# A change to a kernel

A Trainium2 kernel in raw Bass. Each change is traced through the code before it is run; then its result is given, and at the end why.

## The inputs

The reference program's inputs, by name, type and shape:

~~~text
L0_attn_x: float32 [1, 2048, 128]
L0_attn_q_w: float32 [128, 128]
L0_attn_k_w: float32 [128, 128]
L0_attn_v_w: float32 [128, 128]
L0_attn_o_w: float32 [128, 128]
L0_attn_o_b: float32 [128]
L0_attn_unity_scale: float32 []
L0_ffn_W_exp: float32 [128, 512]
L0_ffn_b_exp: float32 [512]
L0_ffn_up_weights: float32 [9, 256, 2, 2]
L0_ffn_up_bias: float32 [512]
L0_ffn_down_weights: float32 [9, 256, 2, 2]
L0_ffn_W_con: float32 [512, 128]
L0_ffn_b_con: float32 [128]
L0_ffn_down_bias: float32 [128]
~~~

## The kernel

This version passes the check below. Parts that the changes do not touch are left out, as marked.

~~~python
from contextlib import ExitStack
import math
import numpy as np
import concourse.bass as bass
from concourse import mybir
F32 = mybir.dt.float32
I32 = mybir.dt.int32
BF16 = mybir.dt.bfloat16
ACT = mybir.ActivationFunctionType
ALU = mybir.AluOpType
AX = mybir.AxisListType
P = 128
S = 2048
NT = S // P
QB = 512
NB = S // QB
TB = QB // P
HID = 512
NC = HID // P
STAGES = 9
NH = 16
D = 8
G = 4
NG = NH // G
STRIDE = 4
LOCAL = 8
KEYS = S // STRIDE
NCH = KEYS // P
PARTS = 3
PROD = PARTS * PARTS * D
ROWS = PROD + PARTS
UPN = NC * (2 ** STAGES // NC - 2)
MIX = 2 * NC
NEAR = 2 * MIX + UPN
SLOT_LOADS = PARTS + 3
W = 64
WIN = 3 * (W + 2 * LOCAL) // 4
WSTEP = 3 * W // 4
PADK = 3 * LOCAL // 4
LK = 3 * S // 4 + 32
TK = 3 * P // 4
BW = (TB - 1) * TK + P
VC = 32
V1 = D + 1
VSW = 3 * V1
VLW = 2 * V1
XLW = 3 * S // 4 + 16
BIG = -1.0e30
EPS = 1e-5
SAFE = 68.0
CUBE = math.sqrt(0.375)
SC = 2 * QB
NSTEP = 9
def program(nc, x, q_w, k_w, v_w, o_w, o_b, unity, w_exp_t, b_exp, up_near, up_far, up_b, dn_w, w_con, b_con, dn_b,
# ... lines 55 to 58 left out
    with ctx:
        def sb(name, shape, dt=F32):
            return ctx.enter_context(nc.sbuf_tensor(name, shape, dt))
        def sem(name):
            return ctx.enter_context(nc.semaphore(name))
        q_st = nc.dram_tensor("q_parts", [NB, PARTS, PARTS, P, QB], BF16, kind="Internal").ap()
        ks_st = nc.dram_tensor("k_strided_parts", [NCH, PARTS, P, P], BF16, kind="Internal").ap()
        kl_st = nc.dram_tensor("k_local_parts", [PARTS, P, LK], BF16, kind="Internal").ap()
        m_st = nc.dram_tensor("neg_max_by_query", [PARTS, NB, NH * TB, P], BF16, kind="Internal").ap()
        X = sb("resid", [P, NT, P])
        XN = sb("xnorm", [P, 2, TB, P])
        XT = sb("xnorm_t", [P, QB])
        GH = sb("gelu_h", [P, NC, QB])
        UPW = sb("up_folded", [P, HID])
        PRO = sb("prologue_or_parts", [P, 6 * QB])
        WUP = PRO[:, 0:NEAR]
        WDN = PRO[:, NEAR:2 * NEAR]
        WT = PRO[:, 2 * NEAR:2 * NEAR + HID].rearrange("p (c d) -> p c d", c=NC)
        FAR = PRO[:, 2 * NEAR + HID:2 * NEAR + 3 * HID].rearrange("p (i n) -> p i n", i=2)
        SEL = PRO[:, 2 * NEAR + 3 * HID:2 * NEAR + 3 * HID + 2 * P].rearrange("p (i k) -> p i k", i=2)
        DNW = sb("down_folded", [P, NC, P])
        WCON = sb("w_con_sb", [P, NC, P])
        ARENA = sb("probs_all", [P, 10 * SC])
        BEX = sb("b_exp_sb", [P, NC])
        UBC = sb("up_bias_sb", [P, NC])
        BUP = sb("bias_up", [P, NC])
        KUP = sb("up_mix", [P, NC, NC])
        KU = sb("up_mixed", [P, NC, NC])
        XB = sb("minus_mean_rstd", [P, TB])
        YB = sb("ffn_bias", [P, 2, P])
        OBB = sb("o_bias", [P, P])
        STAT = sb("stats", [P, NT, 6])
        MV = sb("mean_var", [P, NT, 2])
        VE = sb("var_eps", [P, NT])
        RS = sb("rstd", [P, NT])
        ID = sb("ident_sb", [P, P])
        IDB = sb("identb_sb", [P, P], BF16)
        MK = sb("mask_k_sb", [P, TB + 2, W])
        MQ = sb("mask_q_sb", [P, NT, WIN], BF16)
        QW = sb("q_w_sb", [P, P])
        KW = sb("k_w_sb", [P, P])
        VW = sb("v_w_sb", [P, P])
        OW = sb("o_w_sb", [P, P])
        UN = sb("unity_sb", [P, 1])
        SG = sb("sigm", [P, 4])
        QK = [ARENA[:, o:o + 2 * QB] for o in (12 * QB, 18 * QB)]
        QKR = ARENA[:, 16 * QB:18 * QB]
        LASTP = sb("last_parts", [P, 3 * QB])
        QKP = [t[:, o:o + 3 * QB].bitcast(BF16).rearrange("p (i s) -> p i s", i=PARTS) for t, o in ((PRO, 0), (PRO, 3 * QB), (PRO, 0), (LASTP, 0))]
        SOF, LOF = QB, QB + P
        VS = sb("v_strided", [P, NCH, NH * VSW + VC - VLW])
        VL = sb("v_local", [P, NT, NH * VLW + VC - VLW])
        ZB = sb("zerosb", [P, LK - PADK - 3 * S // 4], BF16)
        XN2 = sb("xnorm2", [P, TB, P])
        XT2 = sb("xnorm2_t", [P, QB])
        XTS = sb("xnorm2_t_strided", [P, NB, P])
        XTL = sb("xnorm2_t_local", [P, XLW])
        RSN = sb("rstd_tmp", [P, NT])
        BM = sb("head_mask_sb", [P, 2, P])
        BQ = sb("bound_queries", [P, P])
        BG = sb("grams", [P, 2, P])
        BG2 = sb("grams_squared", [P, 2, P])
        BG4 = sb("fourth_squares", [P, 2, P])
        BR = sb("bound_sums", [P, 2])
        BT = sb("bound_traces", [P, 2])
        BP = sb("bound_product", [P, 1])
        BF = sb("bound_kept", [P, 1])
        BO = sb("minus_one", [P, 1])
        BC = sb("bound_count", [1, 1])
        FLAG = sb("bounded", [1, 1], mybir.dt.int32)
        KS = sb("k_strided", [ROWS, NCH, NH, P], BF16)
        QS = sb("q_slots", [ROWS, NG, G, QB], BF16)
        KL = sb("k_local", [ROWS, NG, G, BW], BF16)
        PE_ = ARENA[:, 0:8 * SC].rearrange("p (a h c q) -> p a h c q", a=2, h=G, c=2)
        PL = ARENA[:, 8 * SC:9 * SC].rearrange("p (h t q) -> p h t q", h=G, t=TB)
        OS = sb("o_sb", [P, QB // 2])
        RD = sb("rden", [P, 2, G, 2])
        CT = sb("ctx_rows", [P, TB, P])
        CTT = sb("ctx_t", [P, QB])
        MXS = sb("max_strided", [P, NH, TB])
        MXL = sb("max_local", [P, NH, TB])
        MX = sb("neg_max", [P, NH, TB])
        MT = sb("neg_max_t", [NH * TB, P])
        MR = sb("neg_max_rest", [NH * TB, P])
        MP = sb("neg_max_parts", [NH * TB, PARTS, P], BF16)
        PS = ctx.enter_context(nc.psum_tensor("ps", [P, 8, 512], F32))
# ... lines 145 to 150 left out
        v_zero = sem("v_zero")
        v_ones = sem("v_ones")
        ld_c = sem("ld_c")
        ld_b = sem("ld_b")
# ... lines 155 to 170 left out
        fold_step = sem("fold_step")
        wc_far = sem("wc_far")
        sev_sb = sem("sev_sb")
        wc_mix = sem("wc_mix")
        xb_ready = sem("xb_ready")
        table = sem("table")
        ln_step = sem("ln_step")
        xn_ready = sem("xn_ready")
        xt_ps = sem("xt_ps")
        xt_ready = sem("xt_ready")
        h_ps = sem("h_ps")
        g_ready = sem("g_ready")
        y_ps = sem("y_ps")
        y_half = sem("y_half")
        y_first = sem("y_first")
        y_done = sem("y_done")
        r_ready = sem("r_ready")
        x_out = sem("x_out")
        qx_ready = sem("qx_ready")
        qt_ps = sem("qt_ps")
        qt_ready = sem("qt_ready")
        qkv_ps = sem("qkv_ps")
        qk_ready = sem("qk_ready")
        v_ready = sem("v_ready")
        split = sem("split")
        ks_out = [sem(f"ks_out{b}") for b in range(NB)]
        kl_out = [sem(f"kl_out{b}") for b in range(NB)]
        q_out = [sem(f"q_out{b}") for b in range(NB)]
        pl_ready = sem("pl_ready")
        sig = sem("sig")
        ld_ks = [sem(f"ld_ks{b}") for b in range(NB)]
        ld_mq = sem("ld_mq")
        one_set = sem("one_set")
        bq_ready = sem("bq_ready")
        bd_ps = sem("bd_ps")
        bd_act = sem("bd_act")
        bd_step = sem("bd_step")
        flag_set = sem("flag_set")
        mx_ps = sem("mx_ps")
        mx_red = sem("mx_red")
        mx_step = sem("mx_step")
        mt_ps = sem("mt_ps")
        mt_step = sem("mt_step")
        mx_out = sem("mx_out")
        ld_q = [sem(f"ld_q{g}") for g in range(NG)]
        s_ps = sem("s_ps")
        p_ready = sem("p_ready")
        pv_done = sem("pv_done")
        o_ps = sem("o_ps")
# ... lines 220 to 231 left out
        obias_added = sem("obias_added")
        def levels(n, at):
            out, size = [], n
            while size <= NC * HID:
                out.append(ARENA[:, at:at + size])
                at += size
                size *= 2
            return out
        UPB = [WUP[:, 2 * MIX:2 * MIX + 2 * NC]] + levels(4 * NC, 0)[:STAGES - 3]
        DNB = [WDN[:, 2 * MIX:2 * MIX + 2 * NC]] + levels(4 * NC, 2 * HID)[:STAGES - 3]
        UP7, UP7S, UP8 = ARENA[:, 2048:3072], ARENA[:, 3072:3584], ARENA[:, 3584:4608]
        SEVENS = ARENA[:, 7680:8704]
        CON8, CON4, CONM, CONS = ARENA[:, 4608:5632], ARENA[:, 5632:6144], ARENA[:, 6144:7168], ARENA[:, 7168:7680]
        def pairs_of(b):
            return range(max(0, TB * b - 1), TB * b + TB - (b < NB - 1))
        last_splits = [(NB - 2, 0), (NB - 1, 0), (NB - 2, 1), (NB - 2, 2), (NB - 1, 1), (NB - 1, 2)]
        def split_seen(b, part):
            return 4 * b + 4 if b < NB - 2 else 4 * (NB - 2) + 4 * last_splits.index((b, part)) + 4
        def hidden(b):
            return GH if b % 2 == 0 or b < NB else ARENA[:, 0:NC * QB].rearrange("p (c q) -> p c q", c=NC)
        def down_bank(b, t):
            return PS[:, 0, :] if b % NB == NB - 1 and t < 2 else PS[:, 5, :]
        block = ctx.enter_context(nc.Block())
        @block.sync
        def _(sp):
# ... lines 257 to 263 left out
            sp.dma_start(KW[:, :], k_w).then_inc(ld_c, 16)
            sp.dma_start(VW[:, :], v_w).then_inc(ld_c, 16)
            sp.dma_start(OW[:, :], o_w).then_inc(ld_c, 16)
            sp.dma_start(YB[:, 0, :], b_con.partition_broadcast(P)).then_inc(ld_c, 16)
# ... lines 268 to 280 left out
            def write_strided(b):
                sp.wait_ge(split, split_seen(b, 0))
                sp.dma_start(ks_st[b].rearrange("j p k -> p j k"), QKP[b][:, :, SOF:LOF]).then_inc(ks_out[b], 16)
            def load_strided(b):
                sp.wait_ge(ks_out[b], 16)
                for i in range(PARTS):
                    sp.dma_start(KS[i * PARTS * D:(i + 1) * PARTS * D, b, :, :].rearrange("r h k -> r (h k)"),
                                 ks_st[b].rearrange("j (d h) k -> (j d) (h k)", h=NH)).then_inc(ld_ks[b], 16)
            def write_local(b):
                sp.wait_ge(split, split_seen(b, 1))
                sp.dma_start(kl_st[:, :, PADK + 3 * P * b:PADK + 3 * P * (b + 1)].rearrange("j p k -> p j k"),
                             QKP[b][:, :, LOF:2 * QB]).then_inc(kl_out[b], 16)
            def write_q(b):
                sp.wait_ge(split, split_seen(b, 2))
                for j in range(PARTS):
                    sp.dma_start(q_st[b, :, j].rearrange("i p s -> p i s"), QKP[b][:, :, 0:QB]).then_inc(q_out[b], 16)
            def load_q(it, g, done):
                src = q_st[it].rearrange("i j (d h) s -> (i j d) h s", h=NH)[:, G * g:G * (g + 1), :]
                sp.dma_start(QS[0:PROD, g, :, :], src).then_inc(done, 16)
            def load_k(it, g, done):
                keys = kl_st.rearrange("j (d h) s -> (j d) h s", h=NH)[:, G * g:G * (g + 1), it * 3 * P:it * 3 * P + BW]
                for i in range(PARTS):
                    sp.dma_start(KL[i * PARTS * D:(i + 1) * PARTS * D, g, :, :], keys).then_inc(done, 16)
            def load_max(it, g, done):
                sp.dma_start(QS[PROD:ROWS, g, :, :],
                             m_st[:, it, G * g * TB:(G * g + G) * TB, :].rearrange("i (h t) c -> i h (t c)", h=G)
                             ).then_inc(done, 16)
            def load_ones(it, g):
                hs = slice(G * g, G * g + G)
                sp.dma_start(KL[PROD:ROWS, g, :, :], ones_l[:, hs, it * 3 * P:it * 3 * P + BW]).then_inc(ld_q[g], 16)
# ... lines 311 to 381 left out
        def _(pool):
# ... lines 383 to 386 left out
            pool.memset(VS[:, :, :], 0.0).then_inc(v_zero, 1)
            pool.memset(VL[:, :, :], 0.0).then_inc(v_zero, 1)
            pool.wait_ge(v_zero, 2)
            pool.memset(VS[:, :, 0:NH * VSW].rearrange("p c (h k) -> p c h k", h=NH)[:, :, :, V1 + D:V1 + D + 1], 1.0).then_inc(v_ones, 1)
            for r in range(2):
                pool.wait_ge(v_ones, r + 1)
                pool.memset(VL[r * W:(r + 1) * W, :, 0:NH * VLW].rearrange("p t (h k) -> p t h k", h=NH)[:, :, :, r * V1 + D:r * V1 + D + 1],
                            1.0).then_inc(v_ones, 1)
        @block.tensor
        def _(pe):
            def transpose_block(b):
                if b:
                    pe.wait_ge(xt_ready, b)
                for t in range(TB):
                    pe.wait_ge(xn_ready, TB * b + t + 1)
                    mm = pe.transpose(PS[:, 0, t * P:(t + 1) * P], XN[:, b % 2, t, :], ID[:, :])
                mm.then_inc(xt_ps, 1)
            def ffn_up(b, chunks=range(NC)):
# ... lines 405 to 407 left out
                for c in chunks:
# ... lines 409 to 412 left out
                    if 2 <= b < NB and c == 2:
                        pe.wait_ge(v_ready, 3 * (b - 1))
                    if b % NB:
                        pe.wait_ge(g_ready, NC * (b - 1) + c + 1)
                    pe.matmul(PS[:, 1 + c, :], UPW[:, c * P:(c + 1) * P], XT[:, :], start=True, stop=True).then_inc(h_ps, 1)
            def keep_warm(bank, n):
                for _ in range(n):
                    pe.matmul(PS[:, bank, :], WT[:, 0, :], WT[:, :, :].rearrange("p c d -> p (c d)"), start=True, stop=True)
            def spread(r, i):
                bank = ((3, 3), (2, 2), (6, 7), (4, 5))[r][i]
                return pe.matmul(PS[:, bank, :], SEL[32 * r:32 * r + 1, i, :], FAR[32 * r:32 * r + 1, i, :],
                                 start=(r > 1 or i == 0), stop=(r > 1 or i == 1), skip_group_check=True)
            pe.wait_ge(ld_uf, 16 * 2)
            for r in range(NC):
# ... lines 427 to 433 left out
            for c in range(NC):
                mm = pe.matmul(PS[:, 1, c * P:(c + 1) * P], WT[:, c, :], UPB[STAGES - 3][:, c * P:(c + 1) * P], start=True, stop=True)
            mm.then_inc(upw_ps, 1)
            pe.wait_ge(ld_id, 16)
            transpose_block(0)
            pe.wait_ge(ld_bx, 16 * 2)
            for j in range(NC):
                mm = pe.matmul(PS[:, 3, j:j + 1], UPB[STAGES - 3][:, j * P:(j + 1) * P], BEX[:, j:j + 1], start=True, stop=True)
            mm.then_inc(bup_ps, 1)
            pe.wait_ge(sev_sb, 1)
# ... lines 444 to 447 left out
            for j in range(NC):
                mm = pe.matmul(PS[:, 7, j * P:(j + 1) * P], DNB[-1][:, j * P:(j + 1) * P], CONS[:, j * P:(j + 1) * P], start=True, stop=True)
            mm.then_inc(dnw_ps, 1)
            def ffn_down(b):
                if b == 0:
                    pe.wait_ge(dnw_sb, 1)
                pe.wait_ge(g_ready, NC * (b + 1))
                last = b % NB == NB - 1
                if b % NB and not last:
                    pe.wait_ge(y_done, b)
                for t in range(TB):
                    if last and t == 2:
                        if b < NB:
                            count_kept()
# ... lines 462 to 464 left out
                                       start=(c == 0), stop=(c == NC - 1))
                    if t == 1 and b % NB == NB - 1:
                        mm.then_inc(y_half, 1)
                mm.then_inc(y_ps, 1)
            def turn_rows(b):
                if b:
                    pe.wait_ge(qt_ready, b)
                for t in range(TB):
                    pe.wait_ge(qx_ready, TB * b + t + 1)
                    natural = PS[:, 6, :].rearrange("p (a t r q) -> p a r t q", a=2, t=2, r=2)[:, t // 2, t % 2]
                    mm = pe.transpose(natural, XN2[:, t, :], ID[:, :])
                mm.then_inc(qt_ps, 1)
            def keys_queries(b):
                if b:
                    pe.wait_ge(qk_ready, 3 * b)
                    pe.wait_ge(v_ready, 3 * b)
                pe.wait_ge(qt_ready, b + 1)
                by_stride = XT2[:, :].rearrange("p (a r) -> p a r", r=STRIDE)
                strided = PS[:, 2, 0:P] if b < NB - 1 else PS[:, 0, 0:P]
                pe.matmul(strided, KW[:, :], by_stride[:, :, 0], start=True, stop=True).then_inc(qkv_ps, 1)
                pe.matmul(PS[:, 1, :], QW[:, :], XT2[:, :], start=True, stop=True).then_inc(qkv_ps, 1)
                pe.matmul(PS[:, 2, P:QB].rearrange("p (a r) -> p a r", r=STRIDE - 1), KW[:, :], by_stride[:, :, 1:STRIDE],
                          start=True, stop=True).then_inc(qkv_ps, 1)
            def block_values(b, first, end):
                bank = 3 if b < NB - 1 else 6
                if first == 0:
                    pe.wait_ge(xtl_zero, 2)
                    pe.wait_ge(g_ready, NC * min(b + 2, NB))
                    pe.wait_ge(qtr_ready, b + 1)
                    mm = pe.matmul(PS[:, bank, 0:P], XTS[:, b, :], VW[:, :], start=True, stop=True)
                for n, t in list(enumerate(pairs_of(b), 1))[first:end]:
                    for r in range(2):
                        mm = pe.matmul(PS[r * W:(r + 1) * W, bank + n // TB, n % TB * P:(n % TB + 1) * P],
                                       XTL[:, (2 * t + r) * WSTEP:(2 * t + r) * WSTEP + W], VW[:, :], start=True, stop=True)
                if end is None:
                    mm.then_inc(qkv_ps, 1)
            def gram():
                pe.wait_ge(bq_ready, 1)
                pe.wait_ge(ld_c, 16 * 11)
                pe.matmul(PS[:, 7, 0:P], BQ[:, :], BQ[:, :], start=True, stop=True)
                pe.matmul(PS[:, 7, P:2 * P], KW[:, :], KW[:, :], start=True, stop=True).then_inc(bd_ps, 1)
            def gram_squared():
                pe.wait_ge(bd_step, 1)
                pe.matmul(PS[:, 7, 2 * P:3 * P], BG[:, 0, :], BG[:, 0, :], start=True, stop=True)
                pe.matmul(PS[:, 7, 3 * P:4 * P], BG[:, 1, :], BG[:, 1, :], start=True, stop=True).then_inc(bd_ps, 1)
            def gram_fourth():
                pe.wait_ge(bd_act, 1)
                pe.matmul(PS[:, 7, 0:P], BG2[:, 0, :], BG2[:, 0, :], start=True, stop=True)
                pe.matmul(PS[:, 7, P:2 * P], BG2[:, 1, :], BG2[:, 1, :], start=True, stop=True).then_inc(bd_ps, 1)
            def traces():
                pe.wait_ge(bd_step, 2)
                pe.matmul(PS[:, 7, 2 * P:2 * P + 2], BM[:, 1, :], BR[:, :], start=True, stop=True).then_inc(bd_ps, 1)
            def count_kept():
                pe.wait_ge(one_set, 1)
                pe.wait_ge(bd_step, 5)
                pe.matmul(PS[0:1, 7, 0:1], BF[:, :], BO[:, :], start=True, stop=True).then_inc(bd_ps, 1)
            def keep_clock(bank, n):
                for _ in range(n):
                    pe.matmul(PS[:, bank, :], UPW[:, 0:P], XT[:, :], start=True, stop=True)
            for b in range(NB + 1):
                if 0 < b < NB:
# ... lines 526 to 557 left out
            with nc.body("pe_large_bound", valid_engines=[pe.engine]):
# ... lines 559 to 561 left out
                for it in range(NB):
                    pe.wait_ge(ld_mq, 16 * (PARTS + 1) * NG * (it + 1))
                    for t in range(TB):
                        for j in range(NG + 1):
# ... lines 566 to 571 left out
                            if j < NG:
                                for h in range(G):
                                    mm = pe.matmul(PS[:, half + h, :], QS[0:PROD, j, h, t * P:(t + 1) * P],
                                                   KS[0:PROD, :, G * j + h, :], start=True, stop=True)
                            else:
                                for c in range(2):
                                    pe.matmul(PS[:, half + c, 0:8 * WIN], IDB[:, :],
                                              MQ[:, TB * it + t:TB * it + t + 1, :].to_broadcast([P, 8, WIN]),
                                              start=True, stop=False, skip_group_check=True)
                                    for h in range(8):
                                        hh = 8 * c + h
                                        for w in range(2):
                                            q0 = t * P + w * W
                                            k0 = (2 * t + w) * WSTEP
                                            mm = pe.matmul(PS[w * W:(w + 1) * W, half + c, h * WIN:(h + 1) * WIN],
                                                           QS[0:PROD, hh // G, hh % G, q0:q0 + W],
                                                           KL[0:PROD, hh // G, hh % G, k0:k0 + WIN],
                                                           start=False, stop=(h == 7), skip_group_check=True)
                            mm.then_inc(mx_ps, 1)
                    pe.wait_ge(mx_step, 2 * (it + 1))
                    pe.transpose(PS[0:NH * TB, 0, 0:P], MX[:, :, :].rearrange("p h t -> p (h t)"), ID[:, :]).then_inc(mt_ps, 1)
                pe.wait_ge(mt_step, 5 * NB)
                pe.wait_ge(mx_red, 5 * TB * NB)
# ... lines 595 to 597 left out
            def scores(it, g, s):
# ... lines 599 to 602 left out
                if s < 8:
                    ch, m = s // 2, s % 2
                    for i in range(2):
                        h = 2 * m + i
                        mm = pe.matmul(PS[:, b0 + i, :], KS[:, ch, G * g + h, :], QS[:, g, h, :],
                                       start=True, stop=True)
                else:
                    for h in range(G):
                        for t in range(TB):
                            for r in range(2):
                                w = 2 * t + r
                                mm = pe.matmul(PS[r * W:(r + 1) * W, b0 + h // 2, (h % 2 * TB + t) * W:(h % 2 * TB + t + 1) * W],
                                               KL[:, g, h, w * WSTEP:w * WSTEP + W], QS[:, g, h, w * W:(w + 1) * W], start=True, stop=True)
                mm.then_inc(s_ps, 1)
            def values(it, g, ch):
                n = NG * it + g
                pe.wait_ge(p_ready, NSTEP * n + 2 * ch + 2)
                if ch == 0 and n >= 2:
                    pe.wait_ge(o_ctx, 2 * (n - 1))
                if ch == 0 and it and g == 1:
                    pe.wait_ge(x2_done, it)
                for r in range(2):
                    for h in range(G):
                        at = VSW * (G * g + h) + V1 * (1 - r)
                        probs = PE_[:, ch // 2, h, ch % 2, :].rearrange("p (t r q) -> p r t q", t=TB, r=2)[:, r]
                        mm = pe.matmul(PS[VC * h:VC * (h + 1), 6 + n % 2, 0:QB // 2], VS[:, ch, at:at + VC], probs,
                                       start=(ch == 0 and r == 0), stop=False, skip_group_check=True)
                mm.then_inc(pv_done, 1)
            def values_local(it, g):
                n = NG * it + g
                pe.wait_ge(pl_ready, n + 1)
                for t in range(TB):
                    for h in range(G):
                        at = VLW * (G * g + h)
                        mm = pe.matmul(PS[VC * h:VC * (h + 1), 6 + n % 2, t * W:(t + 1) * W], VL[:, TB * it + t, at:at + VC],
                                       PL[:, h, t, :], start=False, stop=True, skip_group_check=True)
                mm.then_inc(o_ps, 1)
            def turn(it, g):
                n = NG * it + g
                pe.wait_ge(o_sb, n + 1)
                for t in range(2):
                    mm = pe.transpose(PS[:, 6 + n % 2, QB // 2 + t * P:QB // 2 + (t + 1) * P], OS[:, t * P:(t + 1) * P], ID[:, :])
                mm.then_inc(ot_ps, 1)
            def ctx_turn(it):
                pe.wait_ge(o_ctx, 2 * NG * (it + 1))
                for t in range(TB):
                    mm = pe.transpose(PS[:, 7, t * P:(t + 1) * P], CT[:, t, :], ID[:, :])
                mm.then_inc(ct_ps, 1)
            def project(it):
                pe.wait_ge(ct_sb, it + 1)
                for t in range(TB):
                    mm = pe.matmul(PS[:, 7, t * P:(t + 1) * P], CTT[:, t * P:(t + 1) * P], OW[:, :], start=True, stop=True)
                mm.then_inc(op_ps, 1)
            for it in range(NB):
                for g in range(NG):
                    before = (it, g - 1) if g else (it - 1, NG - 1) if it else None
                    pe.wait_ge(ld_q[g], 16 * SLOT_LOADS * (it + 1))
                    for s in range(NSTEP):
                        if it == 0 and g == 0 and s < 8 and s % 2 == 0:
                            pe.wait_ge(ld_ks[s // 2], 16 * PARTS)
                        if it == 0 and g == 0 and s < 2:
                            pe.wait_ge(qk_ready, 3 * NB - 1 + s)
                        scores(it, g, s)
                        if it == 0 and g == 0 and s == 2:
                            block_values(NB - 1, 0, None)
                        if it == 0 and g == 0 and s == 3:
                            pe.wait_ge(v_ready, 3 * NB)
                        if before and s == 1:
                            values(*before, 3)
                        if before and s == 3:
                            values_local(*before)
                        if s in (3, 5, 7):
                            values(it, g, s // 2 - 1)
                        if before and s == (8 if g else 5):
                            turn(*before)
                        if s == 7 and it and g == 0:
                            ctx_turn(it - 1)
                        if s == 0 and it and g == 1:
                            project(it - 1)
            values(NB - 1, NG - 1, 3)
            values_local(NB - 1, NG - 1)
            transpose_block(NB)
            turn(NB - 1, NG - 1)
            ffn_up(NB)
            ctx_turn(NB - 1)
            transpose_block(NB + 1)
            project(NB - 1)
            for b in range(NB + 1, 2 * NB):
                ffn_up(b)
                if b < 2 * NB - 1:
                    transpose_block(b + 1)
                ffn_down(b - 1)
            ffn_down(2 * NB - 1)
        @block.scalar
        def _(act):
# ... lines 698 to 703 left out
            def operand(b):
                act.wait_ge(xt_ps, b + 1)
                if b:
                    act.wait_ge(h_ps, NC * b)
                act.activation(XT[:, :], PS[:, 0, :], ACT.Copy).then_inc(xt_ready, 1)
            def gelu(b):
                for c in range(NC):
                    act.wait_ge(h_ps, NC * b + c + 1)
                    if b and c == 0:
                        act.wait_ge(y_ps, b if b <= NB else b - 1)
                    if b == 0 and c == 0:
                        act.wait_ge(bup_set, 1)
                    act.activation(hidden(b)[:, c, :], PS[:, 1 + c, :], ACT.Gelu, bias=BUP[:, c:c + 1]).then_inc(g_ready, 1)
            def turned(b):
                xs = PS[:, 6, :].rearrange("p (a r) -> p a r", r=STRIDE)
                act.activation(XTS[:, b, :], xs[:, :, 0], ACT.Copy).then_inc(qtr_part, 1)
                act.activation(XTL[:, PADK + 3 * P * b:PADK + 3 * P * (b + 1)].rearrange("p (a r) -> p a r", r=STRIDE - 1), xs[:, :, 1:STRIDE],
                               ACT.Copy).then_inc(qtr_ready, 1)
            def qkv(b):
                q, sk, lk = QK[b % 2][:, 0:QB], QK[b % 2][:, SOF:LOF], QK[b % 2][:, LOF:2 * QB]
                act.wait_ge(qt_ps, b + 1)
                if b:
                    act.wait_ge(qkv_ps, 4 * b)
                act.activation(XT2[:, :], PS[:, 6, :], ACT.Copy).then_inc(qt_ready, 1)
                if b >= 2:
                    act.wait_ge(split, 4 * (b - 1))
                strided = PS[:, 2, 0:P] if b < NB - 1 else PS[:, 0, 0:P]
                if b == NB - 1:
                    act.wait_ge(qkv_ps, 4 * b + 1)
                    act.activation(sk, strided, ACT.Copy).then_inc(qk_ready, 1)
                    turned(b)
                else:
                    turned(b)
                act.wait_ge(qkv_ps, 4 * b + 2)
                if b == 0:
                    act.wait_ge(sig, 3)
                act.activation(q, PS[:, 1, :], ACT.Copy, scale=SG[:, 2:3]).then_inc(qk_ready, 1)
                act.wait_ge(qkv_ps, 4 * b + 3)
                if b < NB - 1:
                    act.activation(sk, strided, ACT.Copy).then_inc(qk_ready, 1)
                act.activation(lk, PS[:, 2, P:QB], ACT.Copy).then_inc(qk_ready, 1)
                if b < NB - 1:
                    values_out(b)
            def values_out(b):
                act.wait_ge(qkv_ps, 4 * b + 4)
                vps = (PS[:, 3:5, :] if b < NB - 1 else PS[:, 6:8, :]).rearrange("p a b -> p (a b)")
                n = len(pairs_of(b))
                act.activation(VS[:, b, 0:NH * VSW].rearrange("p (h k) -> p h k", h=NH)[:, :, V1:V1 + D],
                               vps[:, 0:P].rearrange("p (h d) -> p h d", d=D), ACT.Copy).then_inc(v_ready, 1)
                for r in range(2):
                    rows, ts = slice(r * W, (r + 1) * W), slice(pairs_of(b)[0], pairs_of(b)[0] + n)
                    act.activation(VL[rows, ts, 0:NH * VLW].rearrange("p t (h k) -> p t h k", h=NH)[:, :, :, r * V1:r * V1 + D],
                                   vps[rows, P:(n + 1) * P].rearrange("p (t h d) -> p t h d", t=n, d=D), ACT.Copy).then_inc(v_ready, 1)
            act.wait_ge(ld_un, 16)
            act.activation(SG[:, 0:1], UN[:, :], ACT.Exp, scale=-1.0).then_inc(sig, 1)
            act.wait_ge(sig, 1)
            act.activation(SG[:, 3:4], SG[:, 0:1], ACT.Gelu).then_inc(table, 1)
            act.wait_ge(xb_ready, 1)
            for t in range(TB):
                act.activation(XN[:, 0, t, :], X[:, t, :], ACT.Identity, bias=XB[:, t:t + 1], scale=RS[:, t:t + 1]).then_inc(xn_ready, 1)
            act.wait_ge(wbc, 3)
            act.activation(SEVENS, PS[:, 6:8, :].rearrange("p a b -> p (a b)"), ACT.Copy).then_inc(sev_sb, 1)
            act.wait_ge(ld_dn, 16)
            act.wait_ge(ld_wc, 16)
            for h in range(2):
                for m in range(NC):
                    n = h * NC + m
                    ins = act.activation(CON8[:, n * P:(n + 1) * P], WCON[:, 2 * h + m // 2, :], ACT.Copy, scale=WDN[:, n:n + 1])
            ins.then_inc(wc_far, 1)
            operand(0)
            for b in range(NB + 1):
                if b < NB:
                    gelu(b)
                if b == 0:
# ... lines 778 to 788 left out
                if b == 1:
                    act.wait_ge(v_ones, 3)
                if b >= 1:
                    qkv(b - 1)
# ... lines 793 to 798 left out
            for it in range(NB):
                for g in range(NG):
                    u = NG * it + g
                    for s in range(NSTEP):
# ... lines 803 to 807 left out
                        if s < 8:
# ... lines 809 to 813 left out
                            act.activation(PE_[:, ch // 2, 2 * m:2 * m + 2, ch % 2, :], PS[:, b0:b0 + 2, :], ACT.Exp).then_inc(p_ready, 1)
                        else:
                            if u:
                                act.wait_ge(o_ps, u)
                            else:
                                act.wait_ge(split, split_seen(NB - 1, 2))
                            act.activation(PL[:, :, :, :].rearrange("p h t q -> p (h t q)"),
# ... lines 821 to 829 left out
        def _(dve):
            lnc = [0]
            def ln_link(ins):
                lnc[0] += 1
                ins.then_inc(ln_step, 1)
            def ln_next(ins):
                ln_link(ins)
                dve.wait_ge(ln_step, lnc[0])
            def statistics(a, n):
                for t in range(a, a + n):
                    ln_link(dve.bn_stats(STAT[:, t, :], X[:, t, :]))
            def aggregate(a, n):
                dve.wait_ge(ln_step, lnc[0])
                for t in range(a, a + n):
                    ln_link(dve.bn_aggr(MV[:, t, :], STAT[:, t, :]))
                dve.wait_ge(ln_step, lnc[0])
            def moments(a, n):
                statistics(a, n)
                aggregate(a, n)
            def rstd(a, n):
                v, y, z = VE[:, a:a + n], RS[:, a:a + n], RSN[:, a:a + n]
                ln_next(dve.tensor_scalar(v, MV[:, a:a + n, 1], EPS, None, ALU.add))
                ln_next(dve.tensor_scalar(y.bitcast(I32), v.bitcast(I32), -0.5, float(0x5F1FFFF9), ALU.mult, ALU.add))
                ln_next(dve.scalar_tensor_tensor(z, y, -0.703952253, y, ALU.mult, ALU.mult))
                ln_next(dve.tensor_tensor(z, z, v, ALU.mult))
                ln_next(dve.scalar_tensor_tensor(y, z, 0.703952253 * 2.38924456, y, ALU.add, ALU.mult))
                ln_next(dve.scalar_tensor_tensor(z, y, CUBE, y, ALU.mult, ALU.mult))
                ln_next(dve.tensor_tensor(z, z, v, ALU.mult))
                ln_next(dve.scalar_tensor_tensor(z, z, -1.25 / CUBE, z, ALU.add, ALU.mult))
                ln_next(dve.scalar_tensor_tensor(y, z, 1.875, y, ALU.add, ALU.mult))
            def layernorm(a, n):
                moments(a, n)
                rstd(a, n)
            def normalize(b, xn, done):
                if done is xn_ready:
                    xn = xn[:, b % 2]
                for t in range(TB):
                    i = (b % NB) * TB + t
                    dve.tensor_scalar(xn[:, t, :], X[:, i, :], MV[:, i, 0:1], RS[:, i:i + 1], ALU.subtract, ALU.mult).then_inc(done, 1)
            def add_bias(b):
                ts = slice((b % NB) * TB, (b % NB) * TB + TB)
                dve.wait_ge(xn_ready, TB * (b + 1))
                bias = YB[:, 0:1, :].to_broadcast([P, TB, P])
                dve.scalar_tensor_tensor(X[:, ts, :], bias, 0.5, X[:, ts, :], ALU.mult, ALU.add).then_inc(r_ready, 1)
            def widen(new, old, w, m, done):
                v = new.rearrange("p (m h s) -> p m h s", m=m, h=2)
                o = old.rearrange("p (m s) -> p m s", m=m)[:, :, None, :].to_broadcast(list(v.shape))
                dve.tensor_tensor(v, o, w, ALU.mult).then_inc(done, 1)
            def mix(out, w, done):
                dve.tensor_tensor(out[:, :, :].rearrange("p o j -> p (o j)").rearrange("p (h m k) -> p h m k", h=2, k=2),
                                  w[:, 0:MIX].rearrange("p (h m) -> p h m", h=2)[:, :, :, None].to_broadcast([P, 2, NC, 2]),
                                  w[:, MIX:2 * MIX].rearrange("p (m k) -> p m k", k=2)[:, None, :, :].to_broadcast([P, 2, NC, 2]),
                                  ALU.mult).then_inc(done, 1)
# ... lines 883 to 897 left out
            def pairwise(new, old, w, done):
                o = old[:, :, None].to_broadcast([P, old.shape[-1], 2])
                dve.tensor_tensor(new.rearrange("p (m h) -> p m h", h=2), o, w.rearrange("p (m h) -> p m h", h=2), ALU.mult).then_inc(done, 1)
# ... lines 901 to 952 left out
            def ffn_ahead(b):
                dve.wait_ge(xt_ps, b)
                normalize(b + 1, XN, xn_ready)
            def sum_tiles(b, a, e, done):
                ts = slice((b % NB) * TB + a, (b % NB) * TB + e)
                dve.scalar_tensor_tensor(X[:, ts, :], down_bank(b, a)[:, a * P:e * P].rearrange("p (t d) -> p t d", t=e - a), 0.5, X[:, ts, :],
                                         ALU.mult, ALU.add).then_inc(done, 1)
            def ffn_sum(b):
                add_bias(b)
                dve.wait_ge(r_ready, b + 2)
                last = b % NB == NB - 1
                if last and b < NB:
                    bound_product()
                if last:
                    dve.wait_ge(y_half, b // NB + 1)
                    sum_tiles(b, 0, 2, y_first)
# ... lines 969 to 972 left out
                dve.wait_ge(y_ps, b + 1)
                sum_tiles(b, 2 if last else 0, TB, y_done)
            def split_cols(b, cols, seen):
                x, p, rest = QK[b % 2][:, cols], QKP[b][:, :, cols], QKR[:, cols]
                dve.tensor_copy(p[:, 0, :], x).then_inc(split, 1)
                dve.wait_ge(split, seen + 1)
                dve.tensor_tensor(rest, x, p[:, 0, :], ALU.subtract).then_inc(split, 1)
                dve.wait_ge(split, seen + 2)
                dve.tensor_copy(p[:, 1, :], rest).then_inc(split, 1)
                dve.wait_ge(split, seen + 3)
                dve.tensor_tensor(p[:, 2, :], rest, p[:, 1, :], ALU.subtract).then_inc(split, 1)
            def split_block(b):
                dve.wait_ge(qk_ready, 3 * b + 3)
                split_cols(b, slice(0, 2 * QB), 4 * b)
            def split_part(b, part):
                if (b, part) == last_splits[0]:
                    dve.wait_ge(ks_out[0], 16)
                    dve.wait_ge(q_out[0], 16 * PARTS)
                    dve.wait_ge(kl_out[0], 16)
                dve.wait_ge(qk_ready, 3 * b + (1, 3, 2)[part] if b == NB - 1 else 3 * b + 3)
                split_cols(b, (slice(SOF, LOF), slice(LOF, 2 * QB), slice(0, SOF))[part], split_seen(b, part) - 4)
            def bound_product():
                dve.wait_ge(bd_ps, 4)
                dve.tensor_copy(BT[:, :], PS[:, 7, 2 * P:2 * P + 2]).then_inc(bd_step, 1)
                dve.wait_ge(bd_step, 3)
                dve.tensor_tensor(BP[:, :], BT[:, 0:1], BT[:, 1:2], ALU.mult).then_inc(bd_step, 1)
                dve.wait_ge(bd_step, 4)
                dve.tensor_scalar(BF[:, :], BP[:, :], 1.0, None, ALU.is_le).then_inc(bd_step, 1)
            def bound_flag():
                dve.wait_ge(bd_ps, 5)
                dve.tensor_copy(BC[:, :], PS[0:1, 7, 0:1]).then_inc(bd_step, 1)
                dve.wait_ge(bd_step, 6)
                dve.tensor_scalar(FLAG[:, :], BC[:, :], 0.5 - P, None, ALU.is_le).then_inc(flag_set, 1)
            for b in range(NB):
                ffn_sum(b)
                dve.wait_ge(y_done, b + 1)
                if b < NB - 1:
                    layernorm(b * TB, TB)
                else:
                    statistics(b * TB + 2, 2)
                    aggregate(b * TB, TB)
# ... lines 1014 to 1036 left out
            with nc.body("dve_large_bound", valid_engines=[dve.engine]):
                for it in range(NB):
                    for t in range(TB):
                        for j in range(NG + 1):
# ... lines 1041 to 1043 left out
                            if j < NG:
                                dve.tensor_reduce(MXS[:, G * j:G * j + G, t], PS[:, half:half + 4, :], AX.X, ALU.max).then_inc(mx_red, 1)
                            else:
                                dve.tensor_reduce(MXL[:, :, t].rearrange("p (c h) -> p c h", c=2),
                                                  PS[:, half:half + 2, 0:8 * WIN].rearrange("p c (h k) -> p c h k", h=8),
                                                  AX.X, ALU.max).then_inc(mx_red, 1)
                    dve.wait_ge(mx_red, 5 * TB * (it + 1))
                    dve.tensor_tensor(MX[:, :, :], MXS[:, :, :], MXL[:, :, :], ALU.max).then_inc(mx_step, 1)
                    dve.wait_ge(mx_step, 2 * it + 1)
                    dve.tensor_scalar(MX[:, :, :], MX[:, :, :], -1.0, None, ALU.mult).then_inc(mx_step, 1)
                    dve.wait_ge(mt_ps, it + 1)
                    dve.tensor_copy(MT[:, :], PS[0:NH * TB, 0, 0:P]).then_inc(mt_step, 1)
                    dve.wait_ge(mt_step, 5 * it + 1)
                    if it:
                        dve.wait_ge(mx_out, 16 * it)
                    dve.tensor_copy(MP[:, 0, :], MT[:, :]).then_inc(mt_step, 1)
                    dve.wait_ge(mt_step, 5 * it + 2)
                    dve.tensor_tensor(MR[:, :], MT[:, :], MP[:, 0, :], ALU.subtract).then_inc(mt_step, 1)
                    dve.wait_ge(mt_step, 5 * it + 3)
                    dve.tensor_copy(MP[:, 1, :], MR[:, :]).then_inc(mt_step, 1)
                    dve.wait_ge(mt_step, 5 * it + 4)
                    dve.tensor_tensor(MP[:, 2, :], MR[:, :], MP[:, 1, :], ALU.subtract).then_inc(mt_step, 1)
                dve.br("dve_bounded")
            nc.switch_bb("dve_bounded")
            dve.wait_ge(qx_ready, TB * NB)
            def finish_unit(it, g):
                n = NG * it + g
                dve.wait_ge(o_ps, n + 1)
                if n:
                    dve.wait_ge(ot_ps, n)
                dve.tensor_copy(OS[:, :], PS[:, 6 + n % 2, 0:QB // 2]).then_inc(o_sb, 1)
                dve.wait_ge(ot_ps, n + 1)
                ov = PS[:, 6 + n % 2, QB // 2:QB].rearrange("p (t h c) -> p t h c", t=2, h=G)
                dve.reciprocal(RD[:, :, :, :], ov[:, :, :, D:D + V1 + 1:V1]).then_inc(o_den, 1)
                dve.wait_ge(o_den, n + 1)
                if g == 0 and it:
                    dve.wait_ge(ct_ps, it)
                for r in range(2):
                    dve.tensor_tensor(CT[:, r:TB:2, G * D * g:G * D * (g + 1)].rearrange("p t (h d) -> p t h d", h=G),
                                      ov[:, :, :, r * V1:r * V1 + D], RD[:, :, :, r:r + 1].to_broadcast([P, 2, G, D]),
                                      ALU.mult).then_inc(o_ctx, 1)
            def finish_block(it):
                ts = slice(it * TB, it * TB + TB)
                dve.tensor_tensor(X[:, ts, :], X[:, ts, :], OBB[:, None, :].to_broadcast([P, TB, P]), ALU.add).then_inc(obias_added, 1)
                dve.wait_ge(ct_ps, it + 1)
                dve.tensor_copy(CTT[:, :], PS[:, 7, :]).then_inc(ct_sb, 1)
                dve.wait_ge(obias_added, it + 1)
                dve.wait_ge(op_ps, it + 1)
                dve.tensor_tensor(X[:, ts, :], PS[:, 7, :].rearrange("p (t d) -> p t d", t=TB), X[:, ts, :],
                                  ALU.add).then_inc(x2_done, 1)
            def mask_local(it, g):
                n = NG * it + g
                dve.wait_ge(p_ready, NSTEP * n + 9)
                edge = 0 if it == 0 else 2 if it == NB - 1 else 1
                band = MK[:, edge:edge + TB, :].rearrange("p t q -> p (t q)")[:, None, :].to_broadcast([P, G, TB * W])
                pl = PL[:, :, :, :].rearrange("p h t q -> p h (t q)")
                dve.scalar_tensor_tensor(pl, pl, 3.0e38, band, ALU.min, ALU.mult).then_inc(pl_ready, 1)
# ... lines 1101 to 1125 left out
def constants():
# ... lines 1127 to 1133 left out
    for t in range(TB + 2):
        for w in range(2):
            key = (0 if t == 0 else NT - 1 if t == TB + 1 else 1) * P + w * W + np.concatenate([rel, np.zeros(W - WIN)])
            mask_k[w, :, t, :] = inside & ((key >= 0) & (key < S))[:, None]
    mq = np.zeros((P, NT, WIN), np.float32)
# ... lines 1139 to 1145 left out
    for i in range(2):
        sel[0, i] = p >> 6 == i
        sel[1, i] = p & 1 == i
    head = np.equal.outer(p % NH, p % NH).astype(np.float32)
    head = np.stack([head * (P * 1.001 / SAFE) ** 2, head], 1)
    ones_l = np.ones((PARTS, NH, LK), np.float32)
    ones_l[:, :, :PADK] = 0.0
    ones_l[:, :, PADK + 3 * S // 4:] = 0.0
    return {
        "ident": np.eye(P, dtype=np.float32), "identb": np.eye(P).astype(bf),
        "mask_k": mask_k.reshape(P, TB + 2, W), "mask_q": mq.astype(bf), "head_mask": head,
        "ones_s": np.ones((PARTS, NCH, NH, P)).astype(bf), "ones_l": ones_l.astype(bf),
        "zeros_q": np.zeros((PARTS, NB, NH * TB, P)).astype(bf), "far_sel": sel,
    }
def mix_layout(w):
    p, h = np.arange(P), np.arange(2)
    far = w[STAGES - 1][h[None, :, None] * P + p[:, None, None]]
    near = w[STAGES - 2][h[None, :, None] * P + p[:, None, None]]
    far, near = far[:, :, 0], near[:, :, 0]
    return np.concatenate([far.transpose(0, 2, 1, 3).reshape(P, -1), near.transpose(0, 2, 1, 3).reshape(P, -1)], 1)
def up_layout(w):
    w = w.reshape(STAGES, HID // 2, 2, 2)
# ... lines 1168 to 1176 left out
    six = w[STAGES - 3][c * (P // 2) + np.arange(P // 2), h[0]]
    return np.concatenate(near, 1), six.transpose(3, 0, 1, 2).reshape(2, HID), seven.reshape(2, HID), eight.reshape(2, HID)
def down_layout(w):
    w = w.reshape(STAGES, HID // 2, 2, 2)
    p, h = np.arange(P)[:, None, None], np.arange(2)
    near = [mix_layout(w)]
    for st in range(STAGES - 3, 0, -1):
        hi = np.arange(NC * 2 ** (6 - st))[:, None]
        near.append(w[st][hi * 2 ** st + (p & (2 ** st - 1)), (p >> st) & 1, h].reshape(P, -1))
    return np.concatenate(near, 1), w[0].transpose(1, 0, 2).reshape(2, HID)
_INS = ["L0_attn_x", "L0_attn_q_w", "L0_attn_k_w", "L0_attn_v_w", "L0_attn_o_w", "L0_attn_o_b", "L0_attn_unity_scale",
        "L0_ffn_W_exp", "L0_ffn_b_exp", "L0_ffn_up_weights", "L0_ffn_up_far", "L0_ffn_up_bias", "L0_ffn_down_weights", "L0_ffn_W_con",
        "L0_ffn_b_con", "L0_ffn_down_bias"]
def kernel(**inputs):
# ... lines 1191 to 1208 left out
    for name, a in arrays.items():
        args.append(nc.dram_tensor(name, a.shape, mybir.dt.from_np(a.dtype), kind="ExternalInput").ap())
    args.append(nc.dram_tensor("out", (1, S, P), F32, kind="ExternalOutput").ap())
# ... lines 1212 to 1215 left out
~~~

## The check

Each version is built for the chip and then run in the instruction-level simulator with its race detector on. The run must end, and the outputs must be finite and agree with the reference within bounds. A version can fail by a data race, a semaphore race, a deadlock, NaN or inf, wrong values, a read of memory that it has not written, or a refusal by the build. The simulator fills memory that was never written with NaN and refuses most reads of bytes that still belong to an earlier tile. The race detector takes semaphore waits and drains, with what follows from them, as order. Queue order serves between TensorE's matmuls and transposes, except in the row-tile case below; on another engine it does not order a compute instruction's write after an earlier compute instruction's read, whatever the distance. It also counts as data races, when nothing orders them, two engines on one PSUM bank and 32-partition quadrant, reads included; two matmuls from different row tiles of one tiling mode into one bank and quadrant; and two Pool instructions in which different Q7 cores both read or both write the same 16 partitions, the cores being counted from each operand's start partition. A wait on an engine's compute instruction covers its earlier compute instructions. Most reads of SBUF or PSUM bytes last written under another tensor's name are refused, padding included.

## Change 1, to the kernel above

~~~diff
--- before.py
+++ after.py
@@ -192,6 +192,7 @@
         qkv_ps = sem("qkv_ps")
         qk_ready = sem("qk_ready")
         v_ready = sem("v_ready")
+        vl_last = sem("vl_last")
         split = sem("split")
         ks_out = [sem(f"ks_out{b}") for b in range(NB)]
         kl_out = [sem(f"kl_out{b}") for b in range(NB)]
@@ -493,8 +494,9 @@
                     pe.wait_ge(qtr_ready, b + 1)
                     mm = pe.matmul(PS[:, bank, 0:P], XTS[:, b, :], VW[:, :], start=True, stop=True)
                 for n, t in list(enumerate(pairs_of(b), 1))[first:end]:
+                    at = n + 2 if b == NB - 1 and n > 1 else n
                     for r in range(2):
-                        mm = pe.matmul(PS[r * W:(r + 1) * W, bank + n // TB, n % TB * P:(n % TB + 1) * P],
+                        mm = pe.matmul(PS[r * W:(r + 1) * W, bank + at // TB, at % TB * P:(at % TB + 1) * P],
                                        XTL[:, (2 * t + r) * WSTEP:(2 * t + r) * WSTEP + W], VW[:, :], start=True, stop=True)
                 if end is None:
                     mm.then_inc(qkv_ps, 1)
@@ -667,6 +669,8 @@
                             block_values(NB - 1, 0, None)
                         if it == 0 and g == 0 and s == 3:
                             pe.wait_ge(v_ready, 3 * NB)
+                        if it == 0 and g == 1 and s == 3:
+                            pe.wait_ge(vl_last, 2)
                         if before and s == 1:
                             values(*before, 3)
                         if before and s == 3:
@@ -747,7 +751,7 @@
             def values_out(b):
                 act.wait_ge(qkv_ps, 4 * b + 4)
                 vps = (PS[:, 3:5, :] if b < NB - 1 else PS[:, 6:8, :]).rearrange("p a b -> p (a b)")
-                n = len(pairs_of(b))
+                n = len(pairs_of(b)) if b < NB - 1 else 1
                 act.activation(VS[:, b, 0:NH * VSW].rearrange("p (h k) -> p h k", h=NH)[:, :, V1:V1 + D],
                                vps[:, 0:P].rearrange("p (h d) -> p h d", d=D), ACT.Copy).then_inc(v_ready, 1)
                 for r in range(2):
@@ -1066,6 +1070,16 @@
                 dve.br("dve_bounded")
             nc.switch_bb("dve_bounded")
             dve.wait_ge(qx_ready, TB * NB)
+            def last_values():
+                dve.wait_ge(qkv_ps, 4 * NB)
+                dve.wait_ge(v_ones, 3)
+                pairs = pairs_of(NB - 1)[1:]
+                n = len(pairs)
+                for r in range(2):
+                    rows, ts = slice(r * W, (r + 1) * W), slice(pairs[0], pairs[0] + n)
+                    dve.tensor_copy(VL[rows, ts, 0:NH * VLW].rearrange("p t (h k) -> p t h k", h=NH)[:, :, :, r * V1:r * V1 + D],
+                                    PS[rows, 7, 0:n * P].rearrange("p (t h d) -> p t h d", t=n, d=D)).then_inc(vl_last, 1)
+            last_values()
             def finish_unit(it, g):
                 n = NG * it + g
                 dve.wait_ge(o_ps, n + 1)
~~~

### Trace

1. The diff, hunk by hunk.
 a. `vl_last = sem("vl_last")`: one new semaphore.
 b. `block_values`: for b = NB - 1 and n > 1 the PSUM column slot becomes `at = n + 2`. This touches banks 6 and 7.
 c. PE main loop: `pe.wait_ge(vl_last, 2)` at it 0, g 1, s 3.
 d. `values_out`: the last block copies only one pair on ScalarE.
 e. VectorE: `last_values()` waits on `qkv_ps` and `v_ones`, copies bank 7 into VL in two halves, and increments `vl_last` twice. It runs after `dve.wait_ge(qx_ready, TB * NB)`.

2. Which slots does hunk b give? With NB = 4, `pairs_of(3)` is range(max(0, 11), 16), that is pairs 11, 12, 13, 14, 15 with n = 1 to 5. The bank is 6 and TB is 4. For n = 1, at = 1: bank 6, columns 128 to 255. For n = 2, at = 4: bank 7, columns 0 to 127. For n = 3, bank 7 from 128; for n = 5, at = 7: bank 7, columns 384 to 511. Nothing passes column 512. The strided values stay in bank 6, columns 0 to 127. For b = 0, `pairs_of(0)` is 0, 1, 2 and at = n, as before. Each output is 128 fp32 in one bank with `start=True, stop=True`. A later start clears written-bits in the bank, but no group here accumulates afterwards, so the data survive.

3. Do the readers agree with those slots? ScalarE, last block: n = 1, `ts` = slice(11, 12), source `vps[rows, P:2P]`, which is bank 6 columns 128 to 255. That holds pair 11. The rearrangement with t = 1 gives [64, 1, 16, 8] on both sides. VectorE: `pairs_of(NB - 1)[1:]` is range(12, 16), n = 4, source `PS[rows, 7, 0:512]`, where t = 0 is pair 12 (at = 4) and t = 3 is pair 15 (at = 7). The destination is `VL[rows, 12:16, ...]`, shape [64, 4, 16, 8], matching the source. The r offset `r * V1` is the one ScalarE uses. Values and places agree.

4. Is the copy legal? VectorE reads fp32 PSUM and writes fp32 SBUF, with three free dimensions and partitions starting at 0 or 64 on both sides. It has one tensor input, so the two-input hang described in the Trainium skill's "VectorE: DVE Perf Modes" cannot start from it: `is_A` there needs two SBUF tensor inputs. Its last dimension steps within the row: 302 floats per pair, heads 18 apart, which stays inside VL.

5. Can the new writes race with Pool's initialisation of VL? Pool's increments of `v_ones` are one for VS and two for VL, total 3. The VL ones memsets follow `pool.wait_ge(v_zero, 2)`. The new `dve.wait_ge(v_ones, 3)` therefore covers both ones memsets and, through them, the zeros. ScalarE writes pair 11 only, and block 2 owns `pairs_of(2)` = 7 to 10. No VL element has two unordered writers. The ones columns, `r * V1 + D`, are outside `r * V1` to `r * V1 + D - 1`.

6. When does `dve.wait_ge(qkv_ps, 4 * NB)` open? Each block gives three increments in `keys_queries` and one at the end of `block_values`. After `keys_queries(3)` the count is 15, and the sixteenth comes only from `block_values(NB - 1, 0, None)`, in the main loop at it 0, g 0, s 2. All increments come from TensorE, whose matmuls complete in program order by the Trainium skill's TensorE page. The final value cannot be reached by another set. It covers both banks' matmuls, since the increment sits on the last.

7. Can that wait deadlock VectorE? Before the sixteenth increment TensorE needs `ld_q[0]`, `ld_ks[0]`, `ld_ks[1]`, `qk_ready`, `xtl_zero`, `g_ready`, `qtr_ready` and the waits inside `scores`, whose head is left out. The q and k loads depend on `split`, written by VectorE. The placement of the calls of `split_part` is left out. The large-bound body, before the new code, makes TensorE wait for `ld_mq` of every it, so the splits must already be issued by then. `QK` and score traffic for s 0 to 2 uses nothing from `finish_unit`, `finish_block` or `mask_local`, the printed VectorE helpers defined after it. ScalarE's step 8 wait on `split_seen(NB - 1, 2)` is likewise met earlier. No cycle appears in the printed lines.

8. Does TensorE overwrite bank 7 before VectorE has read it? After `block_values`, at s 3, `values(0, 0, 0)` has n = 0 and writes bank 6. `values(0, 0, 3)` at g 1, s 1 and `values_local(0, 0)` also have n = 0. The first n = 1 access is `values(0, 1, 0)` at g 1, s 3, into bank 7. In the loop body the line `if it == 0 and g == 1 and s == 3: pe.wait_ge(vl_last, 2)` stands above `if s in (3, 5, 7)`, so the wait is issued first. `turn(0, 0)` is at g 1, s 8 and touches bank 6. `ctx_turn` and `project`, which use bank 7, need `it` nonzero. The setting of `b0` in `scores` is left out, but banks 6 and 7 hold live accumulators during the steps, so a score pair there would destroy them.

9. And bank 6? `pe.wait_ge(v_ready, 3 * NB)` at g 0, s 3 stands above `values(0, 0, 0)`. `values_out` still makes three increments per block, so the total is 12, the same as 3 * NB. ScalarE's three bank 6 reads are finished by then.

10. Do ScalarE and VectorE meet in one bank and quadrant? After the sixteenth increment ScalarE reads `vps` at columns 0 to 255 only, bank 6; VectorE reads bank 7. VectorE's first bank 6 read is `finish_unit(0, 0)`, after `o_ps` reaches 1, which follows TensorE's wait on `v_ready`. ScalarE's earlier bank 7 work, such as `SEVENS`, precedes TensorE's rewriting of that bank. The full-bank write in `block_values` adds columns 256 to 511 to a bank already written there before the change; the bound's VectorE reads of bank 7, ending in `bound_flag`, lie before the branch, and in the large path `pe.wait_ge(mx_red, 5 * TB * NB)` covers the reductions.

11. Who reads VL pairs 12 to 15? `values_local(it, g)` reads `TB * it + t`, so pairs 12 to 15 are read only at it = 3. TensorE passed `vl_last` >= 2 at it 0, so both copies are complete. Pair 11 is read at it = 2, after `v_ready` reached 12. Both halves are needed for each pair, and both engines' copies cover r = 0 and r = 1.

12. Can `vl_last` mislead? Only the two copies increment it, and only the final value is waited for. VectorE has no later reader of VL, so no same-engine read after write arises. One semaphore is a small addition to those declared.

13. Weighing: slots, sizes, counts and banks all agree. The riskiest new access is VectorE's read of bank 7 beside TensorE's accumulation for unit 1. It is closed by `pe.wait_ge(vl_last, 2)` ahead of `values(0, 1, 0)`. The residual doubt is the left-out wait lines in `scores` and the left-out VectorE calls. The forecast is that the version passes.

Verdict before the run: it passes the check (chance of passing: 91 in 100).

### Result

The version passed the check. It also gave the right result on a Trainium2 chip.

## Why change 1 passed

A near version failed with a data race:

~~~text
PsumBankConflict: PSUM bank conflict (core 0): DVE READ(ps) and the earlier Activation READ(ps) both use PSUM bank 6, partitions 0-31, and nothing orders them: the earlier instruction is Activation instruction #82 and engine DVE is only synchronized with Activation instructions through #79.
Prior Instruction I-3781 : ACT Activation wait:S[qkv_ps]>=16 out=[dt.float32@v_strided_set+1347:[[1784, 128], [27, 16], [1, 8]]] in=[dt.float32@ps_set+3328:[[4096, 128], [1, 128]], 0, 1, 0] func=ActivationFunctionType.Copy  update:S[v_ready]++1
[cut]
~~~

From that version to this one (the hunks that bear on the fault; one other is left out):

~~~diff
--- before.py
+++ after.py
@@ -488,14 +488,14 @@
                           start=True, stop=True).then_inc(qkv_ps, 1)
             def block_values(b, first, end):
-                skip = 0 if b < NB - 1 else QB // 2
-                out = (PS[:, 3:5, :] if b < NB - 1 else PS[:, 6:8, :]).rearrange("p a b -> p (a b)")[:, skip:]
+                bank = 3 if b < NB - 1 else 6
                 if first == 0:
                     pe.wait_ge(xtl_zero, 2)
                     pe.wait_ge(g_ready, NC * min(b + 2, NB))
                     pe.wait_ge(qtr_ready, b + 1)
-                    mm = pe.matmul(out[:, 0:P], XTS[:, b, :], VW[:, :], start=True, stop=True)
+                    mm = pe.matmul(PS[:, bank, 0:P], XTS[:, b, :], VW[:, :], start=True, stop=True)
                 for n, t in list(enumerate(pairs_of(b), 1))[first:end]:
+                    at = n + 2 if b == NB - 1 and n > 1 else n
                     for r in range(2):
-                        mm = pe.matmul(out[r * W:(r + 1) * W, n * P:(n + 1) * P],
+                        mm = pe.matmul(PS[r * W:(r + 1) * W, bank + at // TB, at % TB * P:(at % TB + 1) * P],
                                        XTL[:, (2 * t + r) * WSTEP:(2 * t + r) * WSTEP + W], VW[:, :], start=True, stop=True)
                 if end is None:
@@ -751,10 +751,8 @@
             def values_out(b):
                 act.wait_ge(qkv_ps, 4 * b + 4)
-                vps = PS[:, 3:5, :].rearrange("p a b -> p (a b)") if b < NB - 1 else PS[:, 6, QB // 2:QB]
+                vps = (PS[:, 3:5, :] if b < NB - 1 else PS[:, 6:8, :]).rearrange("p a b -> p (a b)")
+                n = len(pairs_of(b)) if b < NB - 1 else 1
                 act.activation(VS[:, b, 0:NH * VSW].rearrange("p (h k) -> p h k", h=NH)[:, :, V1:V1 + D],
                                vps[:, 0:P].rearrange("p (h d) -> p h d", d=D), ACT.Copy).then_inc(v_ready, 1)
-                if b == NB - 1:
-                    return
-                n = len(pairs_of(b))
                 for r in range(2):
                     rows, ts = slice(r * W, (r + 1) * W), slice(pairs_of(b)[0], pairs_of(b)[0] + n)
@@ -1076,11 +1074,10 @@
                 dve.wait_ge(qkv_ps, 4 * NB)
                 dve.wait_ge(v_ones, 3)
-                last = PS[:, 6:8, :].rearrange("p a b -> p (a b)")[:, QB // 2 + P:]
-                pairs = pairs_of(NB - 1)
+                pairs = pairs_of(NB - 1)[1:]
                 n = len(pairs)
                 for r in range(2):
                     rows, ts = slice(r * W, (r + 1) * W), slice(pairs[0], pairs[0] + n)
                     dve.tensor_copy(VL[rows, ts, 0:NH * VLW].rearrange("p t (h k) -> p t h k", h=NH)[:, :, :, r * V1:r * V1 + D],
-                                    last[rows, 0:n * P].rearrange("p (t h d) -> p t h d", t=n, d=D)).then_inc(vl_last, 1)
+                                    PS[rows, 7, 0:n * P].rearrange("p (t h d) -> p t h d", t=n, d=D)).then_inc(vl_last, 1)
             last_values()
             def finish_unit(it, g):
~~~

ScalarE and VectorE both evacuate the last block's values after the same `qkv_ps` value, 16, and nothing orders one against the other. The place most easily broken is therefore one PSUM bank read by both at once. The rule comes from the message: DVE READ and Activation READ on bank 6, partitions 0-31, unordered, are refused. The Trainium skill's PSUM page agrees that read against read collides, even on disjoint columns.

In the near version the values began at column `QB // 2` of bank 6. The message's ScalarE input offset 3328 is 6 * 512 + 256. VectorE's `last` began 128 columns later, at column 384 of the same bank, where pair 11 lay.

Here `at = n + 2 if b == NB - 1 and n > 1 else n` sends pairs 12 to 15 to bank 7. Pair 11 stays in bank 6 beside the strided values. `n = len(pairs_of(b)) if b < NB - 1 else 1` gives both of those to ScalarE, and `pairs_of(NB - 1)[1:]` with `PS[rows, 7, 0:n * P]` keeps VectorE's copy off bank 6.

VectorE's next bank 6 read, in `finish_unit(0, 0)`, needs `o_ps`. TensorE reaches that only after `pe.wait_ge(v_ready, 3 * NB)`, which covers ScalarE's three reads.

The trace in hindsight. Step 10 decided it: ScalarE reads bank 6 and VectorE bank 7. Step 7 overreaches in "The large-bound body, before the new code, makes TensorE wait for `ld_mq` of every it, so the splits must already be issued by then". That wait stands inside `nc.body("pe_large_bound", ...)`, apart from the common path, likely chosen by `FLAG`, so it cannot show on every path that the splits were issued. Step 7's "met earlier", the score banks in step 8 and the earlier bank 7 reads in step 10 rested partly on left-out lines (calls of `split_part`, `b0`, the branch). The pass settles them for the simulated run only. The chip's right result is a separate observation. Which branch ran is not shown.

To carry over. When part of a PSUM evacuation moves to a second engine and both parts wait for the same matmul count, compute each engine's bank and quadrant from the element offset; disjoint columns of one bank still collide, reads included.
